# A change to a kernel

A Trainium2 kernel in raw Bass. Each change is traced through the code before it is run; then its result is given, and at the end why.

## The inputs

From the reference program:

~~~python
kernel_name = 'mk_conv_preact_d1_conv_nchw128_r2_94fca1'
~~~

The reference program's inputs, by name, type and shape:

~~~text
x: float32 [4, 64, 128, 128]
L0_conv_w_qkv: float32 [192, 64]
L0_conv_b_qkv: float32 [192]
L0_conv_w_dw: float32 [192, 1, 3, 3]
L0_conv_b_dw: float32 [192]
L0_conv_temperature: float32 [4, 1, 1]
L0_conv_w_mlp: float32 [64, 64]
L0_conv_b_mlp: float32 [64]
L0_conv_w_proj: float32 [64, 64]
L0_conv_b_proj: float32 [64]
~~~

## The kernel

This version passes the check below. Parts that the changes do not touch are left out, as marked.

~~~python
from contextlib import ExitStack
import numpy as np
import concourse.bass as bass
from concourse import mybir
ALU = mybir.AluOpType
ACT = mybir.ActivationFunctionType
F32 = mybir.dt.float32
AX_X = mybir.AxisListType.X
B, C, H, W = 4, 64, 128, 128
HEADS, WS = 4, 8
HW = WS * WS
QKV = 3 * C
P = 2 * C
PAIRS = B // 2
TAPS = 9
EPS = 1e-5
BAND = 2 * WS
BANDS = H // BAND
CHUNKS = PAIRS * BANDS
COLS = W // WS
HALF = C // 2
NW = 4 * COLS
BATCH = 4
BATCHES = COLS // BATCH
STEPS = CHUNKS * BATCHES
PATCH = WS + 2
NPATCH = PATCH * PATCH
EDGES = 9
K = NPATCH + EDGES
FIXED = NPATCH + 3
TOP = FIXED + 3
PIECE = 12
PIECES = QKV // PIECE
WIDE = 2 * BATCH
STAT_ROWS = 512 // W
STATS = H // STAT_ROWS
SPLIT = 16
GATES = 3
LOOKS = (2, 2, 1, 1)
NEG = -3.0e38
TAP_ROWS = 32
PX = 2
TILES = P // TAP_ROWS
BUILDS = HW // (PX * TILES)
def band_of(n):
    return n if n < BANDS else CHUNKS - 1 - n
def rows_used(n):
    return TOP if band_of(n) == 0 else K if band_of(n) == BANDS - 1 else FIXED
def units():
    order = [("mean", 0), ("var", 0)]
    order += [("dw", 0, v) for v in range(3 * HALF // SPLIT)]
    for i in range(STEPS):
        order += fillers(i)
    return {name: at for at, name in enumerate(order)}
def fillers(i):
    n, a = i // BATCHES + 1, i % BATCHES
    if n == CHUNKS:
        return []
    if a < 2:
        fill = [("mix", n, g) for g in range(8 * a, 8 * a + 8)]
    else:
        fill = [("dw", n, v) for v in range(3 * (a - 2), 3 * (a - 2) + 3)]
    if (n, a) == (BANDS - 1, 0):
        fill += [("mean", 1)]
    if (n, a) == (BANDS - 1, 1):
        fill += [("var", 1)]
    return fill
def gates_in(i):
    return (0, 1) if i == 0 else (i + 1, i + 2) if i % 2 and i + 2 < STEPS else ()
def gelus_in(i):
    a = i % BATCHES
    return (0, 1) if i == 0 else (i, i + 1) if a == 2 else gates_in(i) if a == 3 else ()
def looks_until(i):
    return min(i // BATCHES * sum(LOOKS) + sum(LOOKS[:i % BATCHES]), STATS)
def build(nc, x, taps, hot, edges, weights, out):
    with ExitStack() as ctx:
        def sb(name, shape, dt=F32):
            return ctx.enter_context(nc.sbuf_tensor(name, shape, dt))
        def psum(name, shape):
            return ctx.enter_context(nc.psum_tensor(name, shape, F32))
        def sem(name):
            return ctx.enter_context(nc.semaphore(name))
# ... lines 83 to 85 left out
        staged = sb("staged", [P, 2, BAND, W])
        T = sb("T", [P, BAND + 2, W + 2])
        patches = sb("patches", [P, 2, COLS, NPATCH])
        seen = sb("seen", [P, 2, STAT_ROWS, W])
        scores = sb("scores", [P, WIDE, C])
        probs_t = sb("probs_t", [P, WIDE, C])
        v_t = sb("v_t", [P, BATCH * P])
        gate = sb("gate", [P, GATES, 2, BATCH, HW])
        neg_max = sb("neg_max", [P, WIDE])
        total = sb("total", [P, WIDE])
        inv_total = sb("inv_total", [P, WIDE])
        stats = sb("stats", [P, STATS, 6])
        mean_var = sb("mean_var", [P, 2])
# ... lines 99 to 101 left out
        sizes = (P, P, HW, 2 * P, QKV, C, HW, 1)
        consts = sb("consts", [P, sum(sizes)])
        at = [sum(sizes[:n]) for n in range(len(sizes) + 1)]
        ident, group_mean, mlp, proj, w1, other_head, b_mlp, b_proj = (
            consts[:, at[n]:at[n + 1]] for n in range(len(sizes)))
        tap_w = sb("tap_w", [P, 3, QKV])
        hot_b = patches[:].rearrange("p b w k -> p (b w k)")[:, 0:BUILDS * PX * K].rearrange("p (x k) -> p x k", k=K)
        loaded = qkv[:].rearrange("p a k w c -> p (a k w c)").rearrange("p (r w) -> p r w", w=W)
        first = [loaded[:, n * BAND:(n + 1) * BAND] for n in range(6)] + [staged[:, n] for n in range(2)]
        unit_ps = psum("unit_ps", [P, 4, 512])
        rest_ps = psum("rest_ps", [P, 4, 512])
        banks = [unit_ps, rest_ps]
        work = [unit_ps[:, 0:2], unit_ps[:, 2:4]]
        quarter = [half[:, 2 * m:2 * m + 2] for half in banks for m in range(2)]
        pair_ps = rest_ps[:, 0:2]
        turn_ps, proj_ps = pair_ps[:, 0], pair_ps[:, 1]
        score_ps = rest_ps[:, 2:4]
        gate_ps = score_ps[:, :, BATCH * C:]
        x_in = [sem(f"x_in{n}") for n in range(BANDS)]
        x_last = sem("x_last")
        consts_in = sem("consts_in")
        taps_in = sem("taps_in")
        hot_in = sem("hot_in")
        edges_in = sem("edges_in")
# ... lines 126 to 131 left out
        full = [sem("full0"), sem("full1")]
        free = [sem("free0"), sem("free1")]
# ... lines 134 to 141 left out
        centred = sem("centred")
        deviated = sem("deviated")
        seen_done = sem("seen_done")
        patches_ready = sem("patches_ready")
        gate_done = sem("gate_done")
        scores_done = sem("scores_done")
        v_t_done = sem("v_t_done")
        mix_done = sem("mix_done")
        proj_done = sem("proj_done")
        masked = sem("masked")
        max_ready = sem("max_ready")
        shifted = sem("shifted")
        exp_ready = sem("exp_ready")
        total_ready = sem("total_ready")
        inv_ready = sem("inv_ready")
        probs_ready = sem("probs_ready")
        probs_t_ready = sem("probs_t_ready")
        v_t_ready = sem("v_t_ready")
        gate_biased = sem("gate_biased")
        gate_ready = sem("gate_ready")
        table_loaded = sem("table_loaded")
        mixed_ready = sem("mixed_ready")
        out_ready = sem("out_ready")
        number = units()
        halves = x.rearrange("(j b) c h w -> j (b c) h w", j=PAIRS)
        bands = out.rearrange("(j b) c h w -> j (b c) h w", j=PAIRS)
        def wait_full(engine, unit):
            engine.wait_ge(full[number[unit] % 2], number[unit] // 2 + 1)
        def wait_free(engine, unit):
            engine.wait_ge(free[number[unit] % 2], number[unit] // 2 + 1)
        def buffer(unit):
            return number[unit] % 2
        def band_rows(n):
            top = band_of(n) * BAND - 1
            return max(top, 0), min(top + BAND + 2, H), max(-top, 0)
        def evacuate_first(engine, copy, g):
            engine.wait_ge(first_full[g % 4], g // 4 + 1)
            copy(z[0:NPATCH, :, 4 * g:4 * g + 4].rearrange("p c (b t) -> p c b t", t=2),
                 quarter[g % 4][0:NPATCH, :, 0:2 * QKV].rearrange("p t (b c) -> p c b t", b=2)
                 ).then_inc(first_free[g % 4], 1)
        def evacuate_mix(engine, copy, n, g):
            unit = ("mix", n, g)
            wait_full(engine, unit)
            copy(z[0:NPATCH, :, 4 * g:4 * g + 4].rearrange("p c (b t) -> p c b t", t=2),
                 work[buffer(unit)][0:NPATCH, :, 0:2 * QKV].rearrange("p t (b c) -> p c b t", b=2)
                 ).then_inc(free[buffer(unit)], 1)
        def evacuate_dw(engine, copy, n, v):
            unit = ("dw", n, v)
            if n > 1:
                engine.wait_ge(v_t_done, (n - 1) * BATCHES)
            wait_full(engine, unit)
            kind, at = kind_of(v)
            copy(qkv[:, n % 2, kind, :, at:at + SPLIT],
                 work[buffer(unit)][:].rearrange("p a (c w) -> p w (a c)", w=NW)
                 ).then_inc(free[buffer(unit)], 1)
        def kind_of(v):
            return (2, 0, 1)[v // (HALF // SPLIT)], v % (HALF // SPLIT) * SPLIT
        block = ctx.enter_context(nc.Block())
        @block.sync
        def _(sp):
            def load_t(n):
                sp.wait_ge(patches_ready, n)
                lo, hi, to = band_rows(n)
                sp.dma_start(T[:, to:to + hi - lo, 1:1 + W], halves[n // BANDS, :, lo:hi, :]).then_inc(t_in, 16)
            def prefill(n):
                if n < 2:
                    sp.wait_ge(seen_done, 2 * BANDS)
                else:
                    sp.wait_ge(stored[n % 2], (n // 2) * 16)
                rows = slice(band_of(n) * BAND, (band_of(n) + 1) * BAND)
                sp.dma_start(staged[:, n % 2], halves[n // BANDS, :, rows, :]).then_inc(staged_in[n % 2], 16)
            def load_seen(i):
                for p in range(looks_until(i), looks_until(i + 1)):
                    if p >= 2:
                        sp.wait_ge(seen_done, 2 * BANDS + p - 1)
                    rows = slice(p * STAT_ROWS, (p + 1) * STAT_ROWS)
                    sp.dma_start(seen[:, p % 2], halves[1, :, rows, :]).then_inc(seen_in[p % 2], 16)
            def top_rows(which, p):
                wait_full(sp, ("dw", which * BANDS, 5))
                piece = slice(p * PIECE * NW, (p + 1) * PIECE * NW)
                sp.dma_start(z[FIXED:TOP].rearrange("p c w -> p (c w)")[:, piece],
                             edges[EDGES + 3 * which:EDGES + 3 * which + 3, piece]).then_inc(edges_in, 16)
            def store(n):
                sp.wait_ge(out_ready, (n + 1) * BATCHES)
                rows = slice(band_of(n) * BAND, (band_of(n) + 1) * BAND)
                sp.dma_start(bands[n // BANDS, :, rows, :], staged[:, n % 2]).then_inc(stored[n % 2], 16)
            for n in range(BANDS - 1):
                sp.dma_start(first[n], halves[0, :, n * BAND:(n + 1) * BAND, :]).then_inc(x_in[n], 16)
            sp.dma_start(first[-1][:, 0:BAND // 2], halves[0, :, H - BAND:H - BAND // 2, :]).then_inc(x_in[-1], 16)
            sp.dma_start(first[-1][:, BAND // 2:], halves[0, :, H - BAND // 2:, :]).then_inc(x_last, 16)
            sp.wait_ge(x_last, 16)
            sp.dma_start(z[NPATCH:K].rearrange("p c w -> p (c w)"), edges[0:EDGES]).then_inc(edges_in, 16)
# ... lines 234 to 252 left out
            for a in range(BATCHES):
                sp.wait_ge(out_ready, last * BATCHES + a + 1)
                columns = slice(a * BATCH * WS, (a + 1) * BATCH * WS)
                sp.dma_start(bands[PAIRS - 1, :, 0:BAND, columns],
                             staged[:, last % 2, :, columns]).then_inc(stored[last % 2], 16)
            sp.wait_ge(stored[0], 16 * (CHUNKS // 2))
            sp.wait_ge(stored[1], 16 * (CHUNKS // 2 - 1 + BATCHES))
        @block.gpsimd
        def _(pool):
            nc.gpsimd.memset(zeros[:], 0.0).then_inc(zeroed, 1)
        @block.scalar
        def _(act):
            act.dma_start(tap_w[:], taps).then_inc(taps_in, 16)
            act.dma_start(hot_b, hot).then_inc(hot_in, 16)
            act.dma_start(consts[:], weights).then_inc(consts_in, 16)
            def copy(to, of):
                return nc.scalar.activation(to, of, ACT.Copy)
            def evacuate_build(m):
                act.wait_ge(built, m + 1)
                px = PX * TILES
                copy(dw[0:K, :, m * px:(m + 1) * px].rearrange("p c (r x) -> p c r x", x=PX),
                     banks[m % 2][0:K, :, 0:PX * QKV].rearrange("p r (x c) -> p c r x", x=PX)).then_inc(dw_ready, 1)
            def deviation(pair):
                wait_free(act, ("var", pair))
                nc.scalar.activation(small[:, 3:4], small[:, 2:3], ACT.Sqrt).then_inc(deviated, 1)
            def exponent(i):
                act.wait_ge(shifted, i + 1)
                nc.scalar.activation(scores[:], scores[:], ACT.Exp).then_inc(exp_ready, 1)
            def v_up(i):
                act.wait_ge(v_t_done, i + 1)
                if i:
                    act.wait_ge(mix_done, i)
                nc.scalar.activation(v_t[:], turn_ps, ACT.Copy).then_inc(v_t_ready, 1)
            def gelu(j):
                act.wait_ge(gate_biased, j + 1)
                nc.scalar.activation(gate[:, j % GATES], gate[:, j % GATES], ACT.Gelu).then_inc(gate_ready, 1)
            def exp_table(k):
                if k:
                    act.wait_ge(table_loaded, k)
                nc.scalar.activation(small[:, 7:8], zeros[:, 0:1], ACT.Exp).then_inc(table_loaded, 1)
            for m in range(BUILDS):
                evacuate_build(m)
            act.wait_ge(zeroed, 1)
            nc.scalar.activation(small[:, 6:7], zeros[:, 0:1], ACT.Sqrt)
            act.wait_ge(x_in[0], 16)
            act.wait_ge(x_in[1], 16)
            copy(T[:, 1:, 1:1 + W], loaded[:, 0:BAND + 1]).then_inc(first_copied, 1)
            deviation(0)
            exp_table(0)
# ... lines 302 to 306 left out
            for i in range(STEPS):
                n, a = i // BATCHES + 1, i % BATCHES
                more = n < CHUNKS
                if a < 2:
                    if more:
                        evacuate_mix(act, copy, n, 8 * a)
                        evacuate_mix(act, copy, n, 8 * a + 1)
                    exponent(i)
                    v_up(i)
                    if more:
                        for g in range(8 * a + 2, 8 * a + 6):
                            evacuate_mix(act, copy, n, g)
                if a == 2:
                    v_up(i)
                    exponent(i)
                    if more:
                        evacuate_dw(act, copy, n, 0)
                if a == 3:
                    exponent(i)
                    if more:
                        evacuate_dw(act, copy, n, 3)
                    v_up(i)
                if (n, a) == (BANDS - 1, 2):
                    deviation(1)
                now = gelus_in(i)
                for j in now:
                    gelu(j)
                    if more and a == 3 and j == now[0]:
# ... lines 335 to 346 left out
        def _(dve):
            links = [0]
            def copy(to, of):
                return nc.vector.tensor_copy(to, of)
            def link(ins):
                links[0] += 1
                ins.then_inc(chain, 1)
                dve.wait_ge(chain, links[0])
            def aggregate(pair):
                dve.wait_ge(seen_done, 2 * BANDS + pair * STATS)
                nc.vector.bn_aggr(mean_var[:], stats[:].rearrange("p n k -> p (n k)")).then_inc(aggregated, 1)
            def centre(pair):
                unit = ("mean", pair)
                wait_full(dve, unit)
                mean = norm[:, pair, 0:1]
                nc.vector.tensor_copy(mean, work[buffer(unit)][:, 0, 0:1]).then_inc(free[buffer(unit)], 1)
                wait_free(dve, unit)
                link(nc.vector.tensor_tensor(small[:, 0:1], mean_var[:, 0:1], mean, ALU.subtract))
                nc.vector.scalar_tensor_tensor(small[:, 1:2], small[:, 0:1], small[:, 0:1], mean_var[:, 1:2],
                                               op0=ALU.mult, op1=ALU.add).then_inc(centred, 1)
            def variance(pair):
                unit = ("var", pair)
                wait_full(dve, unit)
                nc.vector.tensor_scalar(small[:, 2:3], work[buffer(unit)][:, 0, 0:1], EPS, None,
                                        ALU.add).then_inc(free[buffer(unit)], 1)
            def normaliser(pair):
                dve.wait_ge(deviated, pair + 1)
                link(nc.vector.reciprocal(small[:, 4:5], small[:, 3:4]))
                link(nc.vector.scalar_tensor_tensor(small[:, 5:6], small[:, 4:5], small[:, 4:5], small[:, 2:3],
                                                    op0=ALU.mult, op1=ALU.mult))
                link(nc.vector.tensor_scalar(small[:, 5:6], small[:, 5:6], -0.5, 1.5, ALU.mult, ALU.add))
                link(nc.vector.tensor_tensor(norm[:, pair, 1:2], small[:, 4:5], small[:, 5:6], ALU.mult))
            def pad(edge, pair):
                size = edge.shape[1] * edge.shape[2]
                over = zeros[:, 0:size] if size <= 2 * (BAND + 2) else zeros[:, 0:1].to_broadcast([P, size])
                over = over.rearrange("p (r c) -> p r c", r=edge.shape[1])
                link(nc.vector.tensor_scalar(edge, over, norm[:, pair, 0:1], None, ALU.add))
            def pads(n):
# ... lines 385 to 399 left out
                if n > 1:
                    wait_full(dve, ("mix", n - 1, COLS - 1))
            def normalise(n, b, at=0, size=COLS):
                pair = n // BANDS
                rows = T[:, b * WS:b * WS + PATCH, at * WS:]
                line = rows.ap[1][0]
                windows = bass.AP(rows.tensor, rows.offset, [rows.ap[0], [WS, size], [line, PATCH], [1, PATCH]])
                last = nc.vector.tensor_scalar(patches[:, b, at:at + size].rearrange("p w (r c) -> p w r c", r=PATCH),
                                               windows, norm[:, pair, 0:1], norm[:, pair, 1:2], ALU.subtract, ALU.mult)
                if b == 1:
                    last.then_inc(patches_ready if at + size == COLS else half_ready, 1)
            def look(p):
                dve.wait_ge(seen_in[p % 2], (p // 2 + 1) * 16)
                nc.vector.bn_stats(stats[:, p], seen[:, p % 2]).then_inc(seen_done, 1)
            def mix(i):
                dve.wait_ge(mix_done, i + 1)
                dve.wait_ge(gate_ready, i + 1)
                held = gate[:, i % GATES].rearrange("p b g y -> p b (g y)")
                nc.vector.tensor_tensor(held, pair_ps[:, :, 0:BATCH * HW], held, ALU.mult).then_inc(mixed_ready, 1)
            def scores_up(i):
                dve.wait_ge(scores_done, i + 1)
                if i:
                    dve.wait_ge(probs_t_ready, i)
                over = [P, 2, BATCH, C]
                nc.vector.tensor_tensor(scores[:].rearrange("p (h g) d -> p h g d", h=2),
                                        score_ps[:, :, 0:BATCH * C].rearrange("p h (g d) -> p h g d", d=C),
                                        other_head.unsqueeze(1).unsqueeze(1).to_broadcast(over),
                                        ALU.add).then_inc(masked, 1)
                dve.wait_ge(masked, i + 1)
                nc.vector.tensor_reduce(neg_max[:], scores[:], AX_X, ALU.max, negate=True).then_inc(max_ready, 1)
                dve.wait_ge(max_ready, i + 1)
                nc.vector.tensor_tensor(scores[:], scores[:], neg_max[:].unsqueeze(2).to_broadcast([P, WIDE, C]),
                                        ALU.add).then_inc(shifted, 1)
            def gate_up(j):
                dve.wait_ge(gate_done, j + 1)
                if j >= GATES:
                    dve.wait_ge(proj_done, j - GATES + 1)
                nc.vector.tensor_tensor(
                    gate[:, j % GATES], gate_ps.rearrange("p b (g y) -> p b g y", y=HW),
                    b_mlp.unsqueeze(1).unsqueeze(1).to_broadcast([P, 2, BATCH, HW]), ALU.add).then_inc(gate_biased, 1)
            def divide(i):
                dve.wait_ge(exp_ready, i + 1)
                nc.vector.tensor_reduce(total[:], scores[:], AX_X, ALU.add).then_inc(total_ready, 1)
                dve.wait_ge(total_ready, i + 1)
                nc.vector.reciprocal(inv_total[:], total[:]).then_inc(inv_ready, 1)
                dve.wait_ge(inv_ready, i + 1)
                nc.vector.tensor_tensor(scores[:], scores[:], inv_total[:].unsqueeze(2).to_broadcast([P, WIDE, C]),
                                        ALU.mult).then_inc(probs_ready, 1)
            def turn(i):
                dve.wait_ge(probs_ready, i + 1)
                if i:
                    dve.wait_ge(mix_done, i)
                nc.vector.transpose(probs_t[:].rearrange("p w d -> p (w d)"),
                                    scores[:].rearrange("p w d -> p (w d)")).then_inc(probs_t_ready, 1)
            def residual(i):
                n, a = i // BATCHES, i % BATCHES
                dve.wait_ge(proj_done, i + 1)
                dve.wait_ge(staged_in[n % 2], (n // 2 + 1) * 16)
                to = staged[:, n % 2, :, a * BATCH * WS:(a + 1) * BATCH * WS]
                nc.vector.scalar_tensor_tensor(to, proj_ps.rearrange("p (r c) -> p r c", r=BAND),
                                               b_proj, to, op0=ALU.add, op1=ALU.add).then_inc(out_ready, 1)
            dve.wait_ge(taps_in, 16)
            wide = tap_w
            nc.vector.tensor_tensor(wide[:, 0], wide[:, 0], wide[:, 1], ALU.mult).then_inc(taps_ready, 1)
            dve.wait_ge(taps_ready, 1)
            nc.vector.tensor_tensor(wide[:, 0], wide[:, 0], wide[:, 2], ALU.mult).then_inc(taps_ready, 1)
            for n in range(BANDS):
                dve.wait_ge(x_in[n], 16)
                for r in range(BAND // STAT_ROWS):
                    if n == BANDS - 1 and r == BAND // STAT_ROWS // 2:
                        dve.wait_ge(x_last, 16)
                    last = nc.vector.bn_stats(stats[:, n * (BAND // STAT_ROWS) + r],
                                              first[n][:, r * STAT_ROWS:(r + 1) * STAT_ROWS])
                last.then_inc(seen_done, 2)
            dve.wait_ge(consts_in, 16)
            aggregate(0)
# ... lines 476 to 489 left out
            for i in range(STEPS):
                n, a = i // BATCHES + 1, i % BATCHES
                if i:
                    mix(i - 1)
                if (n, a) == (BANDS - 1, 1):
                    centre(1)
                if (n, a) == (BANDS - 1, 2):
                    variance(1)
                scores_up(i)
                now = gates_in(i)
                if now:
                    gate_up(now[0])
                elif i:
                    residual(i - 1)
                divide(i)
                turn(i)
                if now:
                    if i:
                        residual(i - 1)
                    gate_up(now[1])
                if n < CHUNKS and a == 2:
                    evacuate_dw(dve, copy, n, 1)
                if (n, a) == (BANDS - 1, 2):
                    normaliser(1)
                if a == 2 and n + 1 < CHUNKS:
                    pads(n + 1)
# ... lines 516 to 525 left out
        def _(pe):
            def take(unit):
                if number[unit] > 1:
                    pe.wait_ge(free[buffer(unit)], number[unit] // 2)
                return work[buffer(unit)]
            def build_dw(m):
                if m > 1:
                    pe.wait_ge(dw_ready, m - 1)
                for x in range(PX):
                    for r in range(TILES):
                        rows = slice(r * TAP_ROWS, (r + 1) * TAP_ROWS)
                        last = nc.tensor.matmul(banks[m % 2][0:K, r, x * QKV:(x + 1) * QKV],
                                                hot_b[rows, m * PX + x, :], tap_w[rows, 0], start=True, stop=True)
                last.then_inc(built, 1)
            def idle_products(count):
                for _ in range(count):
                    nc.tensor.matmul(rest_ps[:, 0, 0:QKV], group_mean, w1, start=True, stop=True)
            def group_mean_of(pair):
                unit = ("mean", pair)
                to = take(unit)
                pe.wait_ge(aggregated, pair + 1)
                nc.tensor.matmul(to[:, 0, 0:1], group_mean, mean_var[:, 0:1], start=True,
                                 stop=True).then_inc(full[buffer(unit)], 1)
            def group_var_of(pair):
                unit = ("var", pair)
                to = take(unit)
                pe.wait_ge(centred, pair + 1)
                nc.tensor.matmul(to[:, 0, 0:1], group_mean, small[:, 1:2], start=True,
                                 stop=True).then_inc(full[buffer(unit)], 1)
            def mix_channels(n, g):
                unit = ("mix", n, g)
                to = take(unit)
                if g == 0:
                    pe.wait_ge(patches_ready, n + 1)
                mix_group(to, g).then_inc(full[buffer(unit)], 1)
            def mix_group(to, g):
                for b in range(2):
                    for t in range(2):
                        image = slice(t * C, (t + 1) * C)
                        last = nc.tensor.matmul(
                            to[0:NPATCH, t, b * QKV:(b + 1) * QKV],
                            patches[image, b, g], w1[image],
                            start=True, stop=True)
                return last
            def mix_first(g):
                if g >= 4:
                    pe.wait_ge(first_free[g % 4], g // 4)
                if g == 0:
                    pe.wait_ge(half_ready, 1)
                    wait_free(pe, ("mean", 0))
                    wait_free(pe, ("var", 0))
                if g == COLS // 2:
                    pe.wait_ge(patches_ready, 1)
                mix_group(quarter[g % 4], g).then_inc(first_full[g % 4], 1)
            def depthwise(n, v):
                unit = ("dw", n, v)
                to = take(unit)
                if v == 0 and n == 0:
                    for m in range(4):
                        pe.wait_ge(first_free[m], COLS // 4)
                if v == 0 and n:
                    wait_free(pe, ("mix", n, COLS - 2))
                    wait_free(pe, ("mix", n, COLS - 1))
                if v == 0:
                    pe.wait_ge(edges_in, 16 * (1 + PIECES * sum(n >= m for m in (BANDS - 1, CHUNKS - 1))))
                used = rows_used(n)
                kind, at = kind_of(v)
                for m in range(SPLIT):
                    for h in range(2):
                        c = kind * C + h * HALF + at + m
                        last = nc.tensor.matmul(to[h * HW:(h + 1) * HW, m // 8, m % 8 * NW:(m % 8 + 1) * NW],
                                                dw[0:used, c, :], z[0:used, c, :], start=True, stop=True)
                last.then_inc(full[buffer(unit)], 1)
            def fill(units):
                for unit in units:
                    if unit[0] == "mix":
                        mix_channels(*unit[1:])
                    elif unit[0] == "dw":
                        depthwise(*unit[1:])
                    elif unit[0] == "mean":
                        group_mean_of(unit[1])
                    else:
                        group_var_of(unit[1])
            def qkv_of(n):
                wait_free(pe, ("dw", n, 4))
                wait_free(pe, ("dw", n, 5))
            def windows(i, g):
                at = 4 * (i % BATCHES * BATCH + g)
                return qkv[:, i // BATCHES % 2, :, at:at + 4].rearrange("p k w c -> p k (w c)")
            def side(b, h):
                return slice((h ^ b) * HW, (h ^ b) * HW + HW)
            def score(i):
                if i:
                    pe.wait_ge(masked, i)
                    pe.wait_ge(gate_biased, max(j for m in range(i) for j in gates_in(m)) + 1)
                for g in range(BATCH):
                    q, k = windows(i, g)[:, 0], windows(i, g)[:, 1]
                    for b in range(2):
                        pair = slice(b * C, (b + 1) * C)
                        for h in range(2):
                            rows = slice(h * HW, (h + 1) * HW)
                            last = nc.tensor.matmul(score_ps[pair, h, g * C:(g + 1) * C], q[rows, pair], k[rows, pair],
                                                    start=True, stop=True)
                last.then_inc(scores_done, 1)
            def gates(j, i):
                pe.wait_ge(masked, i + 1)
                if j:
                    pe.wait_ge(gate_biased, j)
                if j // BATCHES > i // BATCHES:
                    wait_free(pe, ("dw", j // BATCHES, 0))
                    wait_free(pe, ("dw", j // BATCHES, 1))
                for g in range(BATCH):
                    for b in range(2):
                        for h in range(2):
                            rows = slice(h * HW, (h + 1) * HW)
                            last = nc.tensor.matmul(gate_ps[side(b, h), b, g * HW:(g + 1) * HW],
                                                    windows(j, g)[rows, 2, b * C:(b + 1) * C], mlp[rows],
                                                    start=True, stop=True)
                last.then_inc(gate_done, 1)
            def turn_v(i):
                if i:
                    pe.wait_ge(mixed_ready, i)
                for g in range(BATCH):
                    last = nc.tensor.transpose(pair_ps[:, 0, g * P:(g + 1) * P], windows(i, g)[:, 2], ident)
                last.then_inc(v_t_done, 1)
            def apply_probs(i):
                pe.wait_ge(v_t_ready, i + 1)
                pe.wait_ge(probs_t_ready, i + 1)
                if i:
                    pe.wait_ge(out_ready, i)
                for g in range(BATCH):
                    for h in range(2):
                        at = slice((2 * g + h) * HW, (2 * g + h + 1) * HW)
                        for b in range(2):
                            rows = slice(b * C, (b + 1) * C)
                            last = nc.tensor.matmul(pair_ps[side(b, h), b, g * HW:(g + 1) * HW],
                                                    probs_t[rows, h * BATCH + g, :], v_t[rows, at],
                                                    start=True, stop=True)
                last.then_inc(mix_done, 1)
            def project(i):
                pe.wait_ge(mixed_ready, i + 1)
                for b in range(2):
                    last = nc.tensor.matmul(proj_ps[:, b * 4 * HW:(b + 1) * 4 * HW], proj[:, b * P:(b + 1) * P],
                                            gate[:, i % GATES, b].rearrange("p g (r c) -> p r g c", c=WS),
                                            start=True, stop=True)
                last.then_inc(proj_done, 1)
            pe.wait_ge(hot_in, 16)
            pe.wait_ge(taps_ready, 2)
            for m in range(BUILDS):
                build_dw(m)
            pe.wait_ge(dw_ready, BUILDS)
            pe.wait_ge(consts_in, 16)
            idle_products(24)
            group_mean_of(0)
            group_var_of(0)
            idle_products(6)
            for g in range(COLS):
                mix_first(g)
            for v in range(6):
                depthwise(0, v)
            for i in range(STEPS):
                units_now = fillers(i)
                now = gates_in(i)
                cut = (2, 4, 6) if i % BATCHES < 2 else (0, 1, 3) if i % BATCHES == 2 else (1, 2, 3)
                if i % BATCHES == 0:
                    qkv_of(i // BATCHES)
                if i == 0:
                    fill(units_now[:cut[0]])
                score(i)
                if i:
                    fill(units_now[:cut[0]])
                if now:
                    gates(now[0], i)
                if i:
                    project(i - 1)
                turn_v(i)
                fill(units_now[cut[0]:cut[1]])
                if now:
                    gates(now[1], i)
                fill(units_now[cut[1]:cut[2]])
                apply_probs(i)
                fill(units_now[cut[2]:])
            project(STEPS - 1)
_ORDER = ("x", "taps", "hot", "edges", "weights")
def _hot():
    hot = np.zeros((TAP_ROWS, HW, K), np.float32)
    for y in range(WS):
        for x in range(WS):
            at = hot[:, y * WS + x]
            for tap in range(TAPS):
                dy, dx = divmod(tap, 3)
                at[tap, (y + dy) * PATCH + x + dx] = 1
                left, right = x == 0 and dx == 0, x == WS - 1 and dx == 2
                top, bottom = y == 0 and dy == 0, y == WS - 1 and dy == 2
                at[TAPS + tap, NPATCH:] = (1, -left, -right, -top, top and left, top and right,
                                           -bottom, bottom and left, bottom and right)
            at[2 * TAPS, NPATCH] = 1
    return hot.reshape(TAP_ROWS, BUILDS, TILES, PX, K).transpose(2, 0, 1, 3, 4).reshape(P, BUILDS * PX * K)
def _edges():
    w = np.arange(NW)
    g, b = w // 4, w // 2 % 2
    left, right, top, bottom = g == 0, g == COLS - 1, b == 0, b == 1
    top_rows = [top, top & left, top & right]
    rows = [w >= 0, left, right, *top_rows, bottom, bottom & left, bottom & right]
    rows += [w < 0] * 3 + top_rows
    return np.repeat(np.stack(rows)[:, None].astype(np.float32), QKV, 1).reshape(EDGES + 6, QKV * NW)
def _other_head():
    head = np.arange(P) % C // (C // HEADS)
    return np.where(head[:, None] == head[None, :C], 0.0, NEG).astype(np.float32)
def kernel(x, L0_conv_w_qkv, L0_conv_b_qkv, L0_conv_w_dw, L0_conv_b_dw, L0_conv_temperature, L0_conv_w_mlp,
# ... lines 736 to 738 left out
    def everywhere(row):
        return np.broadcast_to(row, (P, row.size))
# ... lines 741 to 750 left out
    proj = np.zeros((2, 2, HALF, 2, 2, C), f)
# ... lines 752 to 770 left out
    for name in _ORDER:
        a = np.ascontiguousarray(arrays[name])
        given[f"in_{name}"] = a
        args.append(nc.dram_tensor(f"in_{name}", a.shape, mybir.dt.from_np(a.dtype), kind="ExternalInput").ap())
    args.append(nc.dram_tensor("out_y", (B, C, H, W), F32, kind="ExternalOutput").ap())
# ... lines 776 to 778 left out
~~~

## The check

Each version is built for the chip and then run in the instruction-level simulator with its race detector on. The run must end, and the outputs must be finite and agree with the reference within bounds. A version can fail by a data race, a semaphore race, a deadlock, NaN or inf, wrong values, a read of memory that it has not written, or a refusal by the build. The simulator fills memory that was never written with NaN and refuses most reads of bytes that still belong to an earlier tile.

## Change 1, to the kernel above

~~~diff
--- before.py
+++ after.py
@@ -50,7 +50,11 @@
     order = [("mean", 0), ("var", 0)]
     order += [("dw", 0, v) for v in range(3 * HALF // SPLIT)]
     for i in range(STEPS):
-        order += fillers(i)
+        fill, turns = fillers(i), turns_in(i)
+        if i == 0:
+            order += fill[:2] + turns + fill[2:]
+        else:
+            order += [*fill[:1], *fill[1:2], *turns, *fill[2:]]
     return {name: at for at, name in enumerate(order)}
 def fillers(i):
     n, a = i // BATCHES + 1, i % BATCHES
@@ -65,11 +69,13 @@
     if (n, a) == (BANDS - 1, 1):
         fill += [("var", 1)]
     return fill
+def turns_in(i):
+    return [("turn", j) for j in (i + 2, i)] if i % BATCHES < 2 else []
 def gates_in(i):
-    return (0, 1) if i == 0 else (i + 1, i + 2) if i % 2 and i + 2 < STEPS else ()
+    return [i + 2, i + 3] if i % 2 == 0 and i + 2 < STEPS else []
 def gelus_in(i):
     a = i % BATCHES
-    return (0, 1) if i == 0 else (i, i + 1) if a == 2 else gates_in(i) if a == 3 else ()
+    return (0, 1) if i == 0 else (i, i + 1) if a == 2 else (i + 1, i + 2) if a == 3 and i + 2 < STEPS else ()
 def looks_until(i):
     return min(i // BATCHES * sum(LOOKS) + sum(LOOKS[:i % BATCHES]), STATS)
 def build(nc, x, taps, hot, edges, weights, out):
@@ -89,7 +95,7 @@
         seen = sb("seen", [P, 2, STAT_ROWS, W])
         scores = sb("scores", [P, WIDE, C])
         probs_t = sb("probs_t", [P, WIDE, C])
-        v_t = sb("v_t", [P, BATCH * P])
+        v_t = sb("v_t", [P, 2, BATCH * P])
         gate = sb("gate", [P, GATES, 2, BATCH, HW])
         neg_max = sb("neg_max", [P, WIDE])
         total = sb("total", [P, WIDE])
@@ -105,6 +111,8 @@
         ident, group_mean, mlp, proj, w1, other_head, b_mlp, b_proj = (
             consts[:, at[n]:at[n + 1]] for n in range(len(sizes)))
         tap_w = sb("tap_w", [P, 3, QKV])
+        late_v_t = tap_w[:].rearrange("p k c -> p (k c)")[:, 0:BATCH * P]
+        v_ts = [v_t[:, 0], v_t[:, 0], v_t[:, 1], late_v_t]
         hot_b = patches[:].rearrange("p b w k -> p (b w k)")[:, 0:BUILDS * PX * K].rearrange("p (x k) -> p x k", k=K)
         loaded = qkv[:].rearrange("p a k w c -> p (a k w c)").rearrange("p (r w) -> p r w", w=W)
         first = [loaded[:, n * BAND:(n + 1) * BAND] for n in range(6)] + [staged[:, n] for n in range(2)]
@@ -114,9 +122,9 @@
         work = [unit_ps[:, 0:2], unit_ps[:, 2:4]]
         quarter = [half[:, 2 * m:2 * m + 2] for half in banks for m in range(2)]
         pair_ps = rest_ps[:, 0:2]
-        turn_ps, proj_ps = pair_ps[:, 0], pair_ps[:, 1]
+        mix_ps, proj_ps = pair_ps[:, :, 0:BATCH * HW], pair_ps[:, :, BATCH * HW:]
         score_ps = rest_ps[:, 2:4]
-        gate_ps = score_ps[:, :, BATCH * C:]
+        gate_ps = [proj_ps, score_ps[:, :, BATCH * C:]]
         x_in = [sem(f"x_in{n}") for n in range(BANDS)]
         x_last = sem("x_last")
         consts_in = sem("consts_in")
@@ -145,7 +153,7 @@
         patches_ready = sem("patches_ready")
         gate_done = sem("gate_done")
         scores_done = sem("scores_done")
-        v_t_done = sem("v_t_done")
+        half_done = sem("half_done")
         mix_done = sem("mix_done")
         proj_done = sem("proj_done")
         masked = sem("masked")
@@ -156,7 +164,6 @@
         inv_ready = sem("inv_ready")
         probs_ready = sem("probs_ready")
         probs_t_ready = sem("probs_t_ready")
-        v_t_ready = sem("v_t_ready")
         gate_biased = sem("gate_biased")
         gate_ready = sem("gate_ready")
         table_loaded = sem("table_loaded")
@@ -188,12 +195,20 @@
         def evacuate_dw(engine, copy, n, v):
             unit = ("dw", n, v)
             if n > 1:
-                engine.wait_ge(v_t_done, (n - 1) * BATCHES)
+                wait_full(engine, ("turn", (n - 1) * BATCHES - 3))
             wait_full(engine, unit)
             kind, at = kind_of(v)
             copy(qkv[:, n % 2, kind, :, at:at + SPLIT],
                  work[buffer(unit)][:].rearrange("p a (c w) -> p w (a c)", w=NW)
                  ).then_inc(free[buffer(unit)], 1)
+        def v_up(engine, copy, i):
+            unit = ("turn", i)
+            used = i if i % BATCHES == 1 else i - 2 if i % BATCHES == 0 else i - 3
+            if used > 0:
+                engine.wait_ge(mix_done, used)
+            wait_full(engine, unit)
+            copy(v_ts[i % BATCHES].rearrange("p (h x) -> p h x", h=2),
+                 work[buffer(unit)][:, :, 0:BATCH * HW]).then_inc(free[buffer(unit)], 1)
         def kind_of(v):
             return (2, 0, 1)[v // (HALF // SPLIT)], v % (HALF // SPLIT) * SPLIT
         block = ctx.enter_context(nc.Block())
@@ -278,11 +293,6 @@
             def exponent(i):
                 act.wait_ge(shifted, i + 1)
                 nc.scalar.activation(scores[:], scores[:], ACT.Exp).then_inc(exp_ready, 1)
-            def v_up(i):
-                act.wait_ge(v_t_done, i + 1)
-                if i:
-                    act.wait_ge(mix_done, i)
-                nc.scalar.activation(v_t[:], turn_ps, ACT.Copy).then_inc(v_t_ready, 1)
             def gelu(j):
                 act.wait_ge(gate_biased, j + 1)
                 nc.scalar.activation(gate[:, j % GATES], gate[:, j % GATES], ACT.Gelu).then_inc(gate_ready, 1)
@@ -312,12 +322,11 @@
                         evacuate_mix(act, copy, n, 8 * a)
                         evacuate_mix(act, copy, n, 8 * a + 1)
                     exponent(i)
-                    v_up(i)
+                    v_up(act, copy, i)
                     if more:
                         for g in range(8 * a + 2, 8 * a + 6):
                             evacuate_mix(act, copy, n, g)
                 if a == 2:
-                    v_up(i)
                     exponent(i)
                     if more:
                         evacuate_dw(act, copy, n, 0)
@@ -325,7 +334,6 @@
                     exponent(i)
                     if more:
                         evacuate_dw(act, copy, n, 3)
-                    v_up(i)
                 if (n, a) == (BANDS - 1, 2):
                     deviation(1)
                 now = gelus_in(i)
@@ -415,7 +423,7 @@
                 dve.wait_ge(mix_done, i + 1)
                 dve.wait_ge(gate_ready, i + 1)
                 held = gate[:, i % GATES].rearrange("p b g y -> p b (g y)")
-                nc.vector.tensor_tensor(held, pair_ps[:, :, 0:BATCH * HW], held, ALU.mult).then_inc(mixed_ready, 1)
+                nc.vector.tensor_tensor(held, mix_ps, held, ALU.mult).then_inc(mixed_ready, 1)
             def scores_up(i):
                 dve.wait_ge(scores_done, i + 1)
                 if i:
@@ -435,7 +443,7 @@
                 if j >= GATES:
                     dve.wait_ge(proj_done, j - GATES + 1)
                 nc.vector.tensor_tensor(
-                    gate[:, j % GATES], gate_ps.rearrange("p b (g y) -> p b g y", y=HW),
+                    gate[:, j % GATES], gate_ps[j % 2].rearrange("p b (g y) -> p b g y", y=HW),
                     b_mlp.unsqueeze(1).unsqueeze(1).to_broadcast([P, 2, BATCH, HW]), ALU.add).then_inc(gate_biased, 1)
             def divide(i):
                 dve.wait_ge(exp_ready, i + 1)
@@ -455,8 +463,8 @@
                 n, a = i // BATCHES, i % BATCHES
                 dve.wait_ge(proj_done, i + 1)
                 dve.wait_ge(staged_in[n % 2], (n // 2 + 1) * 16)
-                to = staged[:, n % 2, :, a * BATCH * WS:(a + 1) * BATCH * WS]
-                nc.vector.scalar_tensor_tensor(to, proj_ps.rearrange("p (r c) -> p r c", r=BAND),
+                to = staged[:, n % 2, :, a * BATCH * WS:(a + 1) * BATCH * WS].rearrange("p (b r) c -> p b r c", b=2)
+                nc.vector.scalar_tensor_tensor(to, proj_ps.rearrange("p b (r c) -> p b r c", r=WS),
                                                b_proj, to, op0=ALU.add, op1=ALU.add).then_inc(out_ready, 1)
             dve.wait_ge(taps_in, 16)
             wide = tap_w
@@ -495,18 +503,20 @@
                     centre(1)
                 if (n, a) == (BANDS - 1, 2):
                     variance(1)
+                now = gates_in(i - 1) if i else [0, 1]
+                if now and a == 1:
+                    gate_up(now[0])
                 scores_up(i)
-                now = gates_in(i)
+                if now and a != 1:
+                    gate_up(now[0])
+                for unit in turns_in(i)[:1]:
+                    v_up(dve, copy, unit[1])
                 if now:
-                    gate_up(now[0])
-                elif i:
+                    gate_up(now[1])
+                if i:
                     residual(i - 1)
                 divide(i)
                 turn(i)
-                if now:
-                    if i:
-                        residual(i - 1)
-                    gate_up(now[1])
                 if n < CHUNKS and a == 2:
                     evacuate_dw(dve, copy, n, 1)
                 if (n, a) == (BANDS - 1, 2):
@@ -602,6 +612,8 @@
                         mix_channels(*unit[1:])
                     elif unit[0] == "dw":
                         depthwise(*unit[1:])
+                    elif unit[0] == "turn":
+                        turn_v(unit[1])
                     elif unit[0] == "mean":
                         group_mean_of(unit[1])
                     else:
@@ -617,20 +629,22 @@
             def score(i):
                 if i:
                     pe.wait_ge(masked, i)
-                    pe.wait_ge(gate_biased, max(j for m in range(i) for j in gates_in(m)) + 1)
                 for g in range(BATCH):
                     q, k = windows(i, g)[:, 0], windows(i, g)[:, 1]
                     for b in range(2):
                         pair = slice(b * C, (b + 1) * C)
                         for h in range(2):
                             rows = slice(h * HW, (h + 1) * HW)
-                            last = nc.tensor.matmul(score_ps[pair, h, g * C:(g + 1) * C], q[rows, pair], k[rows, pair],
+                            last = nc.tensor.matmul(score_ps[pair, h ^ b, g * C:(g + 1) * C], q[rows, pair], k[rows, pair],
                                                     start=True, stop=True)
                 last.then_inc(scores_done, 1)
             def gates(j, i):
-                pe.wait_ge(masked, i + 1)
-                if j:
-                    pe.wait_ge(gate_biased, j)
+                if j > 1:
+                    pe.wait_ge(gate_biased, j - 1)
+                if j % 2 == 0 and i:
+                    pe.wait_ge(out_ready, i)
+                if j % 2 and j > 1:
+                    pe.wait_ge(masked, i + 1)
                 if j // BATCHES > i // BATCHES:
                     wait_free(pe, ("dw", j // BATCHES, 0))
                     wait_free(pe, ("dw", j // BATCHES, 1))
@@ -638,37 +652,59 @@
                     for b in range(2):
                         for h in range(2):
                             rows = slice(h * HW, (h + 1) * HW)
-                            last = nc.tensor.matmul(gate_ps[side(b, h), b, g * HW:(g + 1) * HW],
+                            last = nc.tensor.matmul(gate_ps[j % 2][side(b, h), b, g * HW:(g + 1) * HW],
                                                     windows(j, g)[rows, 2, b * C:(b + 1) * C], mlp[rows],
                                                     start=True, stop=True)
                 last.then_inc(gate_done, 1)
             def turn_v(i):
-                if i:
-                    pe.wait_ge(mixed_ready, i)
+                unit = ("turn", i)
+                to = take(unit)
                 for g in range(BATCH):
-                    last = nc.tensor.transpose(pair_ps[:, 0, g * P:(g + 1) * P], windows(i, g)[:, 2], ident)
-                last.then_inc(v_t_done, 1)
+                    for h in range(2):
+                        rows = slice(h * HW, (h + 1) * HW)
+                        last = nc.tensor.transpose(to[:, h, g * HW:(g + 1) * HW], windows(i, g)[rows, 2],
+                                                   ident[rows, rows])
+                last.then_inc(full[buffer(unit)], 1)
             def apply_probs(i):
-                pe.wait_ge(v_t_ready, i + 1)
+                wait_free(pe, ("turn", i))
                 pe.wait_ge(probs_t_ready, i + 1)
                 if i:
                     pe.wait_ge(out_ready, i)
+                for j in gates_in(i)[:1]:
+                    pe.wait_ge(gate_done, j + 1)
                 for g in range(BATCH):
                     for h in range(2):
-                        at = slice((2 * g + h) * HW, (2 * g + h + 1) * HW)
+                        at = slice((h * BATCH + g) * HW, (h * BATCH + g + 1) * HW)
                         for b in range(2):
                             rows = slice(b * C, (b + 1) * C)
-                            last = nc.tensor.matmul(pair_ps[side(b, h), b, g * HW:(g + 1) * HW],
-                                                    probs_t[rows, h * BATCH + g, :], v_t[rows, at],
+                            last = nc.tensor.matmul(mix_ps[side(b, h), b, g * HW:(g + 1) * HW],
+                                                    probs_t[rows, (h ^ b) * BATCH + g, :], v_ts[i % BATCHES][rows, at],
                                                     start=True, stop=True)
                 last.then_inc(mix_done, 1)
+            def gated(i, rows, b):
+                return gate[rows, i % GATES, b].rearrange("p g (r c) -> p r g c", c=WS)
+            def wait_gated(i):
+                pe.wait_ge(mixed_ready, i + 1)
+                for j in gates_in(i)[:1]:
+                    pe.wait_ge(gate_biased, j + 1)
             def project(i):
-                pe.wait_ge(mixed_ready, i + 1)
+                wait_gated(i)
                 for b in range(2):
-                    last = nc.tensor.matmul(proj_ps[:, b * 4 * HW:(b + 1) * 4 * HW], proj[:, b * P:(b + 1) * P],
-                                            gate[:, i % GATES, b].rearrange("p g (r c) -> p r g c", c=WS),
-                                            start=True, stop=True)
+                    for t in range(2):
+                        last = nc.tensor.matmul(proj_ps[t * C:(t + 1) * C, b],
+                                                proj[:, b * P + t * C:b * P + (t + 1) * C], gated(i, slice(0, P), b),
+                                                start=True, stop=True)
                 last.then_inc(proj_done, 1)
+            def project_half(i, second):
+                if second:
+                    pe.wait_ge(half_done, i // BATCHES * 2 + (i % BATCHES == BATCHES - 1) + 1)
+                else:
+                    wait_gated(i)
+                for b in range(2):
+                    rows = slice((b ^ second) * HW, (b ^ second) * HW + HW)
+                    last = nc.tensor.matmul(proj_ps[:, b], proj[rows, b * P:(b + 1) * P], gated(i, rows, b),
+                                            start=not second, stop=bool(second))
+                last.then_inc(proj_done if second else half_done, 1)
             pe.wait_ge(hot_in, 16)
             pe.wait_ge(taps_ready, 2)
             for m in range(BUILDS):
@@ -684,27 +720,39 @@
             for v in range(6):
                 depthwise(0, v)
             for i in range(STEPS):
-                units_now = fillers(i)
-                now = gates_in(i)
-                cut = (2, 4, 6) if i % BATCHES < 2 else (0, 1, 3) if i % BATCHES == 2 else (1, 2, 3)
-                if i % BATCHES == 0:
+                a, units_now, turns = i % BATCHES, fillers(i), turns_in(i)
+                if a == 0:
                     qkv_of(i // BATCHES)
                 if i == 0:
-                    fill(units_now[:cut[0]])
+                    fill(units_now[:2])
+                    gates(0, 0)
+                    gates(1, 0)
                 score(i)
-                if i:
-                    fill(units_now[:cut[0]])
-                if now:
-                    gates(now[0], i)
-                if i:
+                if not units_now:
                     project(i - 1)
-                turn_v(i)
-                fill(units_now[cut[0]:cut[1]])
-                if now:
-                    gates(now[1], i)
-                fill(units_now[cut[1]:cut[2]])
+                    fill(turns)
+                elif a < 2:
+                    if i:
+                        fill(units_now[:1])
+                        project_half(i - 1, 0)
+                        fill(units_now[1:2])
+                    fill(turns[:1])
+                    if i:
+                        project_half(i - 1, 1)
+                    fill(turns[1:])
+                    fill(units_now[2:6])
+                elif a == 2:
+                    project(i - 1)
+                    fill(units_now)
+                else:
+                    fill(units_now[:1])
+                    project(i - 1)
+                    fill(units_now[1:])
+                for j in gates_in(i):
+                    gates(j, i)
                 apply_probs(i)
-                fill(units_now[cut[2]:])
+                if a < 2:
+                    fill(units_now[6:])
             project(STEPS - 1)
 _ORDER = ("x", "taps", "hot", "edges", "weights")
 def _hot():
~~~

### Trace

1. Hunks in order.
 - `units`/`turns_in`: "turn" units join the two-buffer `unit_ps` stream.
 - `gates_in`: pairs `[i+2, i+3]` on even i. `gelus_in` is rewritten.
 - `v_t` becomes `[P, 2, 512]`. `late_v_t` aliases `tap_w`; `v_ts` has four entries.
 - `mix_ps`/`proj_ps` are columns 0:256 / 256:512 of rest banks 0,1. `gate_ps[0]` is `proj_ps`; `gate_ps[1]` is the upper half of banks 2,3.
 - `half_done` is added; `v_t_done` and `v_t_ready` go.
 - `evacuate_dw` waits on a turn unit. `v_up` is shared by ACT and DVE.
 - DVE order, residual shape, score bank `h ^ b`, gate waits, `turn_v`, `apply_probs`, `project`, `project_half` and the PE loop change.

2. Unit numbering against PE order. i=0: numbering is mix0, mix1, turn2, turn0, mix2.. (8, 9, 10, 11, 12). PE issues `fill(units_now[:2])`, gates, score, turns, `[2:6]`, `[6:]`. Same order. i=5: `[:1]`, `[1:2]`, turn 7, turn 5, rest: same. Steps 60 and 61 issue only turns; a=2,3 have no turns. Each buffer strictly alternates full/free, since `take` waits for the unit two before, so ACT and DVE increments of one `free` semaphore cannot swap.

3. Space. In bytes per partition: staged 16384, T 9360, patches 12800, seen 4096, scores and probs_t 4096, v_t 4096, gate 6144, stats 768, consts 3588, tap_w 2304. qkv (96 rows of 128 by `loaded`) is 49152; z and dw at 192·64 floats are about 49152 each. Sum 211092, plus a few hundred for small tensors, against about 212,800. It fits by about 1.4 KB.

4. `v_ts` lifetimes. 576 floats of `tap_w` hold 512. Slot 0 serves a=0 and a=1. Turn 1 waits `mix_done` ≥ 1; turn 4 waits ≥ 2, covering apply(1). Turn 6 waits ≥ 3, covering apply(2); turn 7 waits ≥ 4, covering apply(3). Turn 3 writes `tap_w` with no mix wait, but its full wait follows every build matmul, and the Trainium skill says matmuls complete in program order. `apply_probs` waits the turn's free. Closed.

5. Turn layout. `[64,128]` transposes through `ident[rows, rows]` to `[128,64]` at bank h, columns g·64. The copy puts it at h·256+g·64, equal to `(h * BATCH + g) * HW`. Row group h writes only bank h, and both operands start on the same partition. Closed.

6. Is qkv overwritten while read? `evacuate_dw(2, v)` waits turn 1, the last turn issued for chunk 0 (turn 3 comes before it). Scores of steps 2 and 3 were taken by DVE through `scores_done` and by ACT through `shifted`; gates through `gate_done`. The dw unit itself is also later on PE. Closed.

7. Score index. Pair b, half h now lies in bank `h ^ b`, so `scores` index `(h^b)*BATCH+g` holds it; `apply_probs` reads the same index. The mask is identical for all groups. Bank 0 gets row tiles 0 / 1 on partitions 0–63 / 64–127, bank 1 the reverse; the gates through `side(b, h)` map identically. No bank × quadrant sees two row tiles from score and gates together.

8. Removed `gate_biased` wait in `score`: can score(i) collide with a read of `gate_ps[1]`? i=0: gates(1) precedes score(0) on PE; DVE reads it after `scores_up(0)`. Before score(1), PE issues gates(3,0), which waits `gate_biased` ≥ 2. i=1: `gate_up(3)` follows `scores_up(1)`, so score(1) is over; score(2) follows apply(1), which waited `probs_t_ready` ≥ 2, issued by DVE after `gate_up(3)`. i=3 is the same with gate 5 and score(4). Score's start flags clear bits, not the finished gate data. Closed.

9. Banks 0,1. gates(2,0) waits `gate_biased` ≥ 1; apply(0) waits `gate_done` ≥ 3, separating row tiles. DVE reads gate 2 after mix(0), hence after apply(0). `project_half(0, 0)` waits `mixed_ready` ≥ 1 and `gate_biased` ≥ 3, so the column overwrite comes after the read. gates(4,2) waits `out_ready` ≥ 2, so residual(1) is over; project(2) waits `gate_biased` ≥ 5. Every apply with i>0 waits `out_ready` ≥ i. Closed.

10. `project_half` accumulation. The first half starts bank b with rows b; the second adds rows `b ^ 1` without start. Between them only `unit_ps` is written, so the bits survive. Row-tile changes are separated by `half_done`: projections 0, 3, 4, 7 need 1, 2, 3, 4, matching increments. Both halves sum the full 128 contraction rows. `project` splits output columns by t with matching start partitions.

11. Residual: `proj_ps` bank b is `[8, 32]`, and `to` splits 16 rows as (b 8). This matches the old b-major columns.

12. Gate slots and Gelu. `gate_up(3)` waits `proj_done` ≥ 1, issued at PE step 1; `gate_up(5)` needs project(2), which needs `gate_up(4)`, earlier on DVE. Gelu: 0,1 at step 0; 2,3 at 2; 4,5 at 3; 6,7 at 6; 8,9 at 7; 62,63 at 62. mix(2) at DVE step 3 needs gelu(2), ACT step 2; mix(6) at step 7 needs gelu(6), ACT step 6. All indices are covered once in order.

13. Cycle question at a=1, i=5. DVE: mix(4), gate_up(6) (needs project(3), PE step 4), scores_up(5), v_up(7), gate_up(7) (needs project(4)), residual(4). PE: score, mix 8, first half (needs mix(4), gate 6), mix 9, turn 7, second half, turn 5. No backward edge. ACT needs `shifted` before v_up(5), supplied by scores_up. At i=61, project(60) precedes turn 63, and needs only mix(60) and gate 62, both earlier on DVE. At i=2, gates(4,2) needs dw(1,0) freed by ACT and dw(1,1) by DVE after turn(2), whose inputs precede apply(2). Closed. The evacuations of mix 6,7 and dw 2,4,5 are partly left out; the dw and late mix PE order around them is essentially unchanged.

14. Weighing: the riskiest access is gate data in `proj_ps` sharing columns with the projection; it is closed by `pe.wait_ge(gate_biased, j + 1)` in `wait_gated` and `pe.wait_ge(out_ready, i)` in `gates`. The next risk is the removed score wait, closed by step 8. Space is tight but fits. No fault was found; a pass is forecast.

Verdict before the run: it passes the check (chance of passing: 84 in 100).

### Result

The version passed the check.

## Why change 1 passed

A near version failed with a data race:

~~~text
PsumBankConflict: PSUM bank conflict (core 0): PE WRITE(rest_ps) and the earlier PE WRITE(rest_ps) both use PSUM bank 6, partitions 64-95, and nothing orders them: the earlier instruction is PE instruction #390 and engine PE is only synchronized with PE instructions through #352. PSUM collision: two Tensor Engine matmuls from different row tiles (stationary operands at SBUF partitions 64 and 0, tiling mode 64x64) write the same PSUM bank quadrant (partitions 64-127 and 64-127) without ordering. The PE array runs different row tiles of one tiling mode concurrently; on trn2 this is NRT error 1004 (PSUM_COLLISION) at 4 or more fp32 columns per matmul and silently wrong sums at 1-2 columns.
[cut]
~~~

From that version to this one (the hunks that bear on the fault; 7 others are left out):

~~~diff
--- before.py
+++ after.py
@@ -646,13 +636,14 @@
                         for h in range(2):
                             rows = slice(h * HW, (h + 1) * HW)
-                            last = nc.tensor.matmul(score_ps[pair, h, g * C:(g + 1) * C], q[rows, pair], k[rows, pair],
+                            last = nc.tensor.matmul(score_ps[pair, h ^ b, g * C:(g + 1) * C], q[rows, pair], k[rows, pair],
                                                     start=True, stop=True)
                 last.then_inc(scores_done, 1)
             def gates(j, i):
-                if j % 2 and i:
-                    pe.wait_ge(masked, i)
+                if j > 1:
                     pe.wait_ge(gate_biased, j - 1)
-                elif i:
+                if j % 2 == 0 and i:
                     pe.wait_ge(out_ready, i)
+                if j % 2 and j > 1:
+                    pe.wait_ge(masked, i + 1)
                 if j // BATCHES > i // BATCHES:
                     wait_free(pe, ("dw", j // BATCHES, 0))
@@ -688,5 +679,5 @@
                             rows = slice(b * C, (b + 1) * C)
                             last = nc.tensor.matmul(mix_ps[side(b, h), b, g * HW:(g + 1) * HW],
-                                                    probs_t[rows, h * BATCH + g, :], v_ts[i % BATCHES][rows, at],
+                                                    probs_t[rows, (h ^ b) * BATCH + g, :], v_ts[i % BATCHES][rows, at],
                                                     start=True, stop=True)
                 last.then_inc(mix_done, 1)
@@ -707,5 +698,5 @@
             def project_half(i, second):
                 if second:
-                    pe.wait_ge(half_done, i // 4 * 2 + (i % 4 == 0) + 1)
+                    pe.wait_ge(half_done, i // BATCHES * 2 + (i % BATCHES == BATCHES - 1) + 1)
                 else:
                     wait_gated(i)
@@ -737,6 +728,4 @@
                     gates(0, 0)
                     gates(1, 0)
-                for j in gate_beside_scores(i):
-                    gates(j, i)
                 score(i)
                 if not units_now:
~~~

The weak point is `gates(1, 0)` followed at once by `score(0)`, with no wait between them. Both write banks 6 and 7. Gates write partitions `side(b, h)`, bank b, from rows h. The line `score_ps[pair, h ^ b, g * C:(g + 1) * C]` gives scores the same map: in bank 6, row tile 0 on partitions 0-63 and row tile 64 on 64-127, and in bank 7 the reverse. `apply_probs` follows with `probs_t[rows, (h ^ b) * BATCH + g, :]`.

The near version wrote `score_ps[pair, h, ...]`, so b=1, h=0 put row tile 0 into bank 6, partitions 64-127. The message names that bank and row tiles 64 and 0.

Counting matmuls from 1, build 64, idle and statistics 32, mix 64 and depthwise 192 end at #352, the synchronized point. Two mix units (8) and `gates(0, 0)` (16) follow, so #390 is `gates(1, 0)` with g=3, b=0, h=1: bank 6, upper half, rows 64. The other instruction is likely `score(0)`.

The rule comes from the message and the Trainium skill's page on PSUM: different row tiles of one tiling mode may not write one bank quadrant unordered. In the kernel before the change, `pe.wait_ge(masked, i + 1)` and the `gate_biased` wait in `score` protected these writes.

On a chip. No chip run of this version is shown, and a pass in the simulator leaves that open.

The trace in hindsight. The forecast was right. Step 7 decided it: it set the row tiles of score and gates side by side per bank and partition half and found the maps equal. Step 8 covered the reads after the removed `gate_biased` wait. Step 3 rests on left-out declarations and step 13 partly on left-out evacuations. The pass settles the space and deadlock doubts for the simulator. Step 10's count 1, 2, 3, 4 for projections 0, 3, 4, 7 also matters: the near expression `(i % 4 == 0)` asks for 2 at projection 0 after a single increment, a likely hang behind the conflict (not run).

To carry over. When a wait between two groups of row-tiled matmuls sharing a PSUM bank is removed, tabulate bank, partition half and stationary start partition for both groups. Where the two groups have one tiling mode, every shared bank quadrant needs one row tile, or a wait or an explicit drain between them, and readers must follow any remapped index.
